# A change to a kernel

A Trainium2 kernel in raw Bass. Each change is traced through the code before it is run; then its result is given, and at the end why.

## The inputs

From the reference program:

~~~python
kernel_name = 'mk_vit_tower_d2_tok_img256_r4_19ad4b'
~~~

The reference program's inputs, by name, type and shape:

~~~text
x: float32 [2, 64, 64, 64]
L0_tok_conv1_w: float32 [16, 64]
L0_tok_conv1_b: float32 [16]
L0_tok_bn_gamma: float32 [16]
L0_tok_bn_beta: float32 [16]
L0_tok_bn_mean: float32 [16]
L0_tok_bn_var: float32 [16]
L0_tok_conv2_w: float32 [9, 16]
L0_tok_conv2_b: float32 [9]
L0_attn_Wq: float32 [64, 64]
L0_attn_bq: float32 [64]
L0_attn_Wk: float32 [64, 64]
L0_attn_bk: float32 [64]
L0_attn_Wv: float32 [64, 64]
L0_attn_bv: float32 [64]
L0_attn_beta: float32 [2]
L0_ffn_Wr: float32 [64, 8]
L0_ffn_W1s: float32 [64, 256]
L0_ffn_b1s: float32 [256]
L0_ffn_W2s: float32 [256, 64]
L0_ffn_b2s: float32 [64]
L0_ffn_W1p: float32 [8, 64, 256]
L0_ffn_b1p: float32 [8, 256]
L0_ffn_W2p: float32 [8, 256, 64]
L0_ffn_b2p: float32 [8, 64]
L1_attn_Wqkv: float32 [64, 192]
L1_attn_bqkv: float32 [192]
L1_ffn_ln1_w: float32 [64]
L1_ffn_ln2_w: float32 [64]
L1_ffn_wq: float32 [64, 64]
L1_ffn_wk: float32 [32, 64]
L1_ffn_wv: float32 [32, 64]
L1_ffn_wo: float32 [64, 64]
L1_ffn_router_w: float32 [8, 64]
L1_ffn_w1: float32 [8, 170, 64]
L1_ffn_w2: float32 [8, 64, 170]
L1_ffn_w3: float32 [8, 170, 64]
~~~

## The kernel

This version passes the check below. Parts that the changes do not touch are left out, as marked.

~~~python
from contextlib import ExitStack
import numpy as np
import concourse.bass as bass
from concourse import mybir
ALU = mybir.AluOpType
ACT = mybir.ActivationFunctionType
F32 = mybir.dt.float32
BF16 = mybir.dt.bfloat16
AX = mybir.AxisListType
P = 128
B = 2
C = 64
S = 64
N = C * S
NT = N // P
T = B * NT
QB = 512
NQ = N // QB
# ... lines 19 to 24 left out
NH, NKV, HD = 4, 2, 16
# ... lines 26 to 33 left out
    def sem(name):
        taken.append(nc.alloc_semaphore(prefix + name))
        return taken[-1]
    return sem
def involution_stage(nc, t, H):
# ... lines 39 to 41 left out
    with ExitStack() as ctx:
        sb = lambda n, s, d=F32: ctx.enter_context(nc.sbuf_tensor(n, s, d))
        ps = lambda n, s, d=F32: ctx.enter_context(nc.psum_tensor(n, s, d))
        sem = stage_semaphores(nc, ctx, "")
        rows = [sb(f"x_rows{i}", [P, B, NT, S + 2]) for i in range(3)]
# ... lines 47 to 58 left out
        zeroed = [sem(f"zeroed{i}") for i in range(3)]
# ... lines 60 to 67 left out
        with nc.Block() as block:
            @block.sync
            def _(sp):
# ... lines 71 to 74 left out
                sp.dma_start(xc[:, 0:N], t["x_chan"][:, 0:N]).then_inc(xc_in[0], 16)
                for im in range(B):
                    for i in (1, 0, 2):
                        if im == 0:
                            sp.wait_ge(zeroed[i], 1)
                        for half_p in range(2):
                            lo, hi = max(0, 1 - i), min(S, S + 1 - i)
                            src = t["x_rows"][half_p * S + lo + i - 1:half_p * S + hi + i - 1, im]
                            sp.dma_start(rows[i][half_p * S + lo:half_p * S + hi, im, :, 1:S + 1],
                                         src).then_inc(rows_in[im], 16)
                    if im == 0:
                        sp.dma_start(xc[:, N:2 * N], t["x_chan"][:, N:2 * N]).then_inc(xc_in[1], 16)
                for im in range(B):
                    sp.wait_ge(wd_ready, (im + 1) * half)
                    sp.dma_start(t["wd_dram"][:, im * N:(im + 1) * N], wd[:, im, :]).then_inc(wd_out, 16)
# ... lines 90 to 130 left out
            def taps(eng, step, prod, t0, t1):
                n = 0
                for im in range(B):
# ... lines 134 to 136 left out
                    for i in range(TAPS):
# ... lines 138 to 142 left out
                        eng.tensor_tensor(acc if i == 0 else prod[:, i % 2, :, :], x, w,
                                          ALU.mult).then_inc(step, 1)
                        n += 1
                        if i:
                            eng.wait_ge(step, n)
                            eng.tensor_tensor(acc, acc, prod[:, i % 2, :, :], ALU.add).then_inc(step, 1)
                            n += 1
            @block.gpsimd
            def _(pool):
                pool.memset(rows[2][:, :, :, :], 0.0).then_inc(zeroed[2], 1)
                taps(pool, g_step, prod_g, DVE_T, NT)
            @block.vector
            def _(dve):
                dve.memset(rows[1][:, :, :, 0:S + 2:S + 1], 0.0).then_inc(zeroed[1], 1)
                dve.memset(rows[0][:, :, :, :], 0.0).then_inc(zeroed[0], 1)
                dve.wait_ge(small_in, 64)
                dve.tensor_scalar(bn[:, 5:6], bn[:, 4:5], 1e-5, None, ALU.add).then_inc(bn_ready, 1)
# ... lines 160 to 163 left out
                dve.tensor_tensor(bn[:, 7:8], bn[:, 0:1], bn[:, 3:4], ALU.subtract).then_inc(bn_ready, 1)
                dve.wait_ge(bn_ready, 4)
                dve.scalar_tensor_tensor(out=bn[:, 7:8], in0=bn[:, 7:8], scalar=bn[:, 6:7], in1=bn[:, 2:3],
                                         op0=ALU.mult, op1=ALU.add).then_inc(bn_ready, 1)
                taps(dve, v_step, prod_v, 0, DVE_T)
def norm_stage(nc, name, H, XT, ident, centred, eps, gain=None, U=None, parts=None):
    turns = U is None
    G = 16
    NG = T // G
    with ExitStack() as ctx:
        sb = lambda n, s, d=F32: ctx.enter_context(nc.sbuf_tensor(name + n, s, d))
        sem = stage_semaphores(nc, ctx, name)
# ... lines 176 to 178 left out
        tr_ps = [ctx.enter_context(nc.psum_tensor(f"{name}tr_ps{i}", [C, G // 4, QB], F32)) for i in range(2)]
# ... lines 180 to 183 left out
        rest = sb("rest", [C, G * P]) if parts else None
        tokens = lambda g: slice(g * G * P, (g + 1) * G * P)
        with nc.Block() as block:
            @block.vector
            def _(dve):
                n = 0
                for g in range(NG + 2 if parts else NG + 1):
                    k = g % 2
                    if g < NG:
                        x = H[:, g * G:(g + 1) * G, :]
                        if centred:
                            dve.tensor_reduce(st[:, 0, k, :], x, AX.X, ALU.add).then_inc(v_step, 1)
                            dve.wait_ge(v_step, n + 1)
                            dve.tensor_scalar(st[:, 0, k, :], st[:, 0, k, :], -1.0 / C, None,
                                              ALU.mult).then_inc(v_step, 1)
# ... lines 199 to 202 left out
                            dve.tensor_tensor(xc[:, k, :, :], x,
                                              st[:, 0, k, :].unsqueeze(2).broadcast_to([P, G, C]),
                                              ALU.add).then_inc(xc_ready, 1)
                    if 0 < g <= NG:
                        k = (g - 1) % 2
                        dve.wait_ge(sq_ready, g)
                        dve.tensor_reduce(st[:, 1, k, :], sq[:, k, :, :], AX.X, ALU.add).then_inc(v_step, 1)
                        dve.wait_ge(v_step, n + 1)
                        dve.tensor_scalar(st[:, 1, k, :], st[:, 1, k, :], 1.0 / C, eps, ALU.mult,
                                          ALU.add).then_inc(var_ready, 1)
# ... lines 213 to 220 left out
                        src = xc[:, k, :, :] if centred else H[:, (g - 1) * G:g * G, :]
                        dst = xc[:, k, :, :] if U is None else U[:, (g - 1) * G:g * G, :]
                        dve.tensor_tensor(dst, src,
                                          st[:, 3, k, :].unsqueeze(2).broadcast_to([P, G, C]),
                                          ALU.mult).then_inc(xn_ready, 1)
                    if parts and g >= 2:
# ... lines 227 to 231 left out
                        dve.scalar_tensor_tensor(
                            out=rest[:, :], in0=tr_ps[m % 2][:, :, :].rearrange("c a q -> c (a q)"),
                            scalar=1.0 if gain is None else gain, in1=hl[0:C, tokens(m)],
                            op0=ALU.mult, op1=ALU.subtract).then_inc(rest_ready, 1)
                        dve.wait_ge(mid_ready, m + 1)
                        dve.tensor_tensor(hl[C:2 * C, tokens(m)], rest[:, :], mh[0:C, tokens(m)],
                                          ALU.subtract).then_inc(low_ready, 1)
            @block.scalar
            def _(act):
                def copy_out(g):
                    act.wait_ge(transposed, g + 1)
                    out = parts[1][0:C, tokens(g)] if parts else XT[:, tokens(g)]
                    src = tr_ps[g % 2][:, :, :].rearrange("c a q -> c (a q)")
                    if gain is None:
                        act.activation(out, src, ACT.Copy).then_inc(xt_ready, 1)
                    else:
                        act.activation(out, src, ACT.Copy, scale=gain).then_inc(xt_ready, 1)
                    if parts:
                        act.wait_ge(rest_ready, g + 1)
                        act.activation(parts[0][0:C, tokens(g)], rest[:, :], ACT.Copy).then_inc(mid_ready, 1)
                for g in range(NG + 1):
                    if g < NG:
# ... lines 254 to 257 left out
                        src = xc[:, g % 2, :, :] if centred else H[:, g * G:(g + 1) * G, :]
                        act.activation(sq[:, g % 2, :, :], src, ACT.Square).then_inc(sq_ready, 1)
# ... lines 260 to 279 left out
M_ROW = 96
class AttentionShape:
    def __init__(self, causal, heads):
        self.causal, self.heads = causal, heads
        self.rows = heads * SUB
# ... lines 285 to 314 left out
    def _schedule(self):
# ... lines 316 to 322 left out
        while f < NQ * SUB:
# ... lines 324 to 340 left out
            at, _, kind = min((max(at, t), order, kind) for at, order, kind in ready)
# ... lines 342 to 390 left out
def attention_core(nc, ctx, name, sh, H, ident, identb, QT, KT, max_operands, V, mask, fin_rhs, ones):
    sb = lambda n, s, d=F32: ctx.enter_context(nc.sbuf_tensor(name + n, s, d))
    ps = lambda n, s, d=F32: ctx.enter_context(nc.psum_tensor(name + n, s, d))
    sem = stage_semaphores(nc, ctx, name + "core_")
    dt = QT.dtype
    heads, rows, halves, mr = sh.heads, sh.rows, sh.halves, sh.m_rows
# ... lines 397 to 401 left out
    max_ps = [ps(f"max_ps{i}", [P, QB]) for i in range(2)]
# ... lines 403 to 405 left out
    mx = sb("mx", [P, rows, NQ])
    nm = sb("nm", [P, 3, rows])
    nm_p = sb("nm_parts", [P, rows, mr], dt)
# ... lines 409 to 418 left out
    total_all = NQ * unit_steps
    v_image = NQ * ((5 if mr > 1 else 0) + SUB)
    f_all, n_all = NQ * SUB, NQ * halves
    turned = fin_ps[0:mr, :] if dt == F32 else fin_ps[0:mr, :].bitcast(BF16)
    def tensor(pe, im):
        turned_before = read_before = 0
        for step, j, i in sh.steps:
            q = sh.order[j]
            if step == "m":
# ... lines 428 to 432 left out
                for a, (qs, ks, k_rows) in enumerate(max_operands):
                    mm = pe.matmul(max_ps[n % 2][:, 0:keys], qs[0:k_rows, h, q0:q0 + P],
                                   ks[0:k_rows, sh.kv(h), c * QB:c * QB + keys], start=(a == 0),
                                   stop=a == len(max_operands) - 1 and not diagonal)
                if diagonal:
                    mm = pe.matmul(max_ps[n % 2][:, keys - P:keys], identb[:, :], mask[:, 0, :],
                                   start=False, stop=True)
                mm.then_inc(max_mm, 1)
            elif step == "u":
# ... lines 442 to 447 left out
                for a, (h, k) in enumerate(pair):
                    mm = pe.matmul(exp_ps[n % 2][:, a, c0:QB], KT[0:k_exp, sh.kv(h), k * P:(k + 1) * P],
                                   QT[0:k_exp, h, q * QB + c0:(q + 1) * QB], start=True, stop=not diagonal)
# ... lines 451 to 454 left out
            elif step == "p":
                pe.wait_ge(exp_done, im * sh.unit_all + sh.unit_first[j] + (i + 1) * PU)
                if i == 0 and j > 0:
                    pe.wait_ge(o_copied, im * NQ + j)
                for u in range(i * PU, (i + 1) * PU):
                    pair, c0, _ = sh.units[j][u]
                    n = sh.unit_first[j] + u
                    for a, (h, k) in enumerate(pair):
                        row = sh.sum_rows * (h if sh.causal else a)
                        mm = pe.matmul(o_ps[row:row + sh.sum_rows, c0:QB], V[:, k, sh.kv(h), :],
# ... lines 465 to 467 left out
            elif step == "n":
                pe.wait_ge(nm_ready, im * NQ + j + 1)
# ... lines 470 to 477 left out
            elif step == "f":
                if i == 0:
                    pe.wait_ge(o_copied, im * NQ + j + 1)
# ... lines 481 to 511 left out
    def vector(dve, im):
# ... lines 513 to 518 left out
        for step, j, i in sh.steps:
            q = sh.order[j]
            if step == "m":
# ... lines 522 to 524 left out
                dve.tensor_reduce(mx[:, h * SUB + s, c:c + 1], max_ps[n % 2][:, 0:keys], AX.X,
                                  ALU.max).then_inc(max_read, 1)
            elif step == "c":
                dve.wait_ge(max_read, im * sh.max_all + sh.max_first[j + 1])
                tiles = mx[:, :, 0:sh.chunks(q)]
                if mr == 1:
                    dve.tensor_reduce(nm_p[:, :, 0], tiles, AX.X, ALU.max, negate=True).then_inc(nm_ready, 1)
                    dve.wait_ge(nm_ready, im * NQ + j + 1)
                else:
                    own_step(dve.tensor_reduce(nm[:, 0, :], tiles, AX.X, ALU.max, negate=True))
                    own_step(dve.tensor_copy(nm_p[:, :, 0], nm[:, 0, :]))
                    own_step(dve.tensor_tensor(nm[:, 1, :], nm[:, 0, :], nm_p[:, :, 0], ALU.subtract))
                    own_step(dve.tensor_copy(nm_p[:, :, 1], nm[:, 1, :]))
                    own_step(dve.tensor_tensor(nm[:, 2, :], nm[:, 1, :], nm_p[:, :, 1], ALU.subtract))
                    dve.tensor_copy(nm_p[:, :, 2], nm[:, 2, :]).then_inc(nm_ready, 1)
            elif step == "n":
                dve.wait_ge(nm_turned, im * n_all + j * halves + i + 1)
                hs = slice(i * heads // halves, (i + 1) * heads // halves)
                dve.tensor_copy(QT[M_ROW:M_ROW + mr, hs, q * QB:(q + 1) * QB],
                                turned[:, 0:per * P].rearrange("m (h t) -> m h t", t=QB)
                                ).then_inc(nm_rows, 1)
            elif step == "f":
# ... lines 547 to 550 left out
                if heads == 1:
                    h_tile = H[:, bass.ds(im * NT + (q * SUB + i), 1), :]
                    dve.scalar_tensor_tensor(out=h_tile, in0=fin[:, :, 0:C], scalar=rec[:, 0:1], in1=h_tile,
                                             op0=ALU.mult, op1=ALU.add).then_inc(fin_read, 1)
                else:
                    dve.wait_ge(head_step, (im * f_all + n + 1) * 3)
                    dve.tensor_tensor(scaled[:, n % 2, :, :], fin[:, :, 0:C],
                                      rec[:, :].unsqueeze(2).broadcast_to([P, heads, C]),
                                      ALU.mult).then_inc(fin_read, 1)
    def heads_onto_h(pool, im):
        for step, j, i in sh.steps:
# ... lines 562 to 568 left out
            pool.tensor_tensor(tile[:, 0:2, :], tile[:, 0:2, :], tile[:, 2:4, :], ALU.add).then_inc(head_step, 1)
            pool.wait_ge(head_step, count(1))
            pool.tensor_tensor(tile[:, 0, :], tile[:, 0, :], tile[:, 1, :], ALU.add).then_inc(head_step, 1)
            pool.wait_ge(head_step, count(2))
            pool.tensor_tensor(h_tile, h_tile, tile[:, 0:1, :], ALU.add).then_inc(head_step, 1)
            pool.wait_ge(head_step, count(3))
    def sum_of_units(pool, im):
        for step, j, i in sh.steps:
# ... lines 577 to 581 left out
            if i == 1:
                if j >= 2:
                    pool.wait_ge(fin_mm, im * f_all + (j - 1) * SUB)
                pool.tensor_tensor(block_sum, probs[:, (n - 1) % NP, :, :], probs[:, n % NP, :, :],
                                   ALU.add).then_inc(total_step, 1)
            else:
                pool.wait_ge(total_step, im * total_all + j * unit_steps + i - 1)
                pool.tensor_tensor(block_sum, block_sum, probs[:, n % NP, :, :], ALU.add).then_inc(total_step, 1)
    return tensor, scalar, vector, sum_of_units if heads == 1 else heads_onto_h, head_step, exp_ps, max_ps
def attention0_stage(nc, t, H, XT, ident, identb):
    sh = AttentionShape(causal=False, heads=1)
    with ExitStack() as ctx:
        sb = lambda n, s, d=F32: ctx.enter_context(nc.sbuf_tensor("at0_" + n, s, d))
        sem = stage_semaphores(nc, ctx, "at0_")
        QT, KT = sb("QT", [P, 1, N]), sb("KT", [P, 1, N])
# ... lines 597 to 603 stand in the diff
        w = sb("wqkv", [C, 3 * C])
        bias = sb("bias", [P, 2])
        beta = sb("beta", [P, 1])
        bv = sb("bias_v", [P, C])
        tensor, scalar, vector, sum_of_units, _, exp_ps, max_ps = attention_core(
            nc, ctx, "at0_", sh, H, ident, identb, QT, KT,
            [(QM[0], KM[0], P), (QM[1], KM[1], C + 16)], V, None, fin_rhs[:, :], ones[:, :])
# ... lines 611 to 617 stand in the diff
        with nc.Block() as block:
            @block.sync
            def _(sp):
                for im in range(B):
                    if im:
                        sp.wait_ge(v_mm, im * VG)
                    sp.dma_start(xb[:, :], XT[:, im * N:(im + 1) * N]).then_inc(x_in, 16)
                    if im == 0:
                        sp.dma_start(w[:, :], t["at0_w"]).then_inc(w_in, 16)
# ... lines 627 to 662 stand in the diff
                        if c >= 2:
                            pe.wait_ge(k_high, im * NQ + c - 1)
                            pe.wait_ge(q_ready, im * NQ + c - 1)
# ... lines 666 to 679 stand in the diff
                    pe.wait_ge(q_copy, im * NQ + NQ)
# ... lines 681 to 690 stand in the diff
                        cols = slice(c * QB, (c + 1) * QB)
                        keys = exp_ps[c % 2][C:2 * C, 0, :]
                        act.activation(KT[0:C, 0, cols], keys, ACT.Identity, bias=bias[C:2 * C, 1:2]).then_inc(k_ready, 1)
                        act.activation(KM[0][C:2 * C, 0, cols], keys, ACT.Identity,
                                       bias=bias[C:2 * C, 1:2]).then_inc(k_high, 1)
                        act.activation(QM[0][0:C, 0, cols], QT[0:C, 0, cols], ACT.Copy).then_inc(q_high, 1)
                        act.activation(QM[1][0:C, 0, cols], QT[0:C, 0, cols], ACT.Copy).then_inc(q_copy, 1)
                    scalar(act, im)
            def split(dve, im, c):
                cols = slice(c * QB, (c + 1) * QB)
                dve.wait_ge(k_ready, im * NQ + c + 1)
                dve.tensor_copy(KM[0][0:C, 0, cols], KT[0:C, 0, cols]).then_inc(k_split, 1)
                dve.wait_ge(q_high, im * NQ + c + 1)
                dve.tensor_tensor(QM[0][C:2 * C, 0, cols], QT[0:C, 0, cols], QM[0][0:C, 0, cols],
                                  ALU.subtract).then_inc(q_split, 1)
# ... lines 706 to 723 stand in the diff
                        dve.wait_ge(qk_mm, im * NQ + c + 1)
                        dve.tensor_scalar(QT[0:C, 0, cols], exp_ps[c % 2][0:C, 0, :],
# ... lines 726 to 738 stand in the diff
    HQK = NH + NKV
    GT = 8
    NG = NT // GT
    with ExitStack() as ctx:
        sb = lambda n, s, d=F32: ctx.enter_context(nc.sbuf_tensor("at1_" + n, s, d))
        sem = stage_semaphores(nc, ctx, "at1_")
        QT, KT = sb("QT", [P, NH, N], BF16), sb("KT", [P, NKV, N], BF16)
        V = sb("V", [P, NT, NKV, 32])
        xb = sb("x_image", [C, 2, GT * P])
        w = sb("wqkv", [C, P])
        wo = sb("wo", [P, NH * (C + 1)])
        mask = sb("mask", [P, 2, P], BF16)
        cos, sin = sb("cos", [P, NT, HD // 2]), sb("sin", [P, NT, HD // 2])
        qk = sb("qk", [P, GT, HQK, HD])
        rot = sb("rot", [P, GT, HQK, HD])
# ... lines 754 to 756 left out
        tensor, scalar, vector, heads_onto_h, head_step, exp_ps, max_ps = attention_core(
            nc, ctx, "at1_", sh, U, ident, identb, QT, KT, [(QT, KT, M_ROW)], V, mask, wo[:, :], None)
        w_in, x_in, filled = sem("w_in"), [sem("x_in0"), sem("x_in1")], sem("filled")
        qkv_mm, qk_ready, v_ready, rope = sem("qkv_mm"), sem("qk_ready"), sem("v_ready"), sem("rope")
# ... lines 761 to 764 left out
        TURN = [(QA, QT, slice(0, 2), lambda: exp_ps[0][:, 0, :]), (QA, QT, slice(2, 4), lambda: exp_ps[0][:, 1, :]),
                (KA, KT, slice(0, 2), lambda: exp_ps[1][:, 0, :])]
# ... lines 767 to 770 left out
        def spread(copy, slots, dst, src_heads, done):
            for p, slots_of_part in enumerate(slots):
                for s in slots_of_part:
                    ins = copy(dst[:, :, :, s, :], part[:, p, :, src_heads, :])
            ins.then_inc(done, 1)
        with nc.Block() as block:
            @block.sync
            def _(sp):
                for n in range(B * NG):
                    if n >= 2:
                        sp.wait_ge(qkv_mm, (n - 1) * CG)
                    sp.dma_start(xb[:, n % 2, :], XT[:, n * GT * P:(n + 1) * GT * P]).then_inc(x_in[n % 2], 16)
                    if n == 0:
                        for dst, src in loads:
                            sp.dma_start(dst, src).then_inc(w_in, 16)
            @block.gpsimd
            def _(pool):
                pool.memset(V[:, :, :, HD:32], 0.0).then_inc(filled, 1)
                pool.wait_ge(filled, 1)
                pool.memset(V[:, :, :, HD:HD + 1], 1.0).then_inc(filled, 1)
                pool.wait_ge(filled, 2)
                pool.memset(KT[M_ROW:M_ROW + sh.m_rows, :, :], 1.0).then_inc(filled, 1)
                pool.wait_ge(filled, 3)
                with pool.Fori(0, B) as im:
                    heads_onto_h(pool, im)
# ... lines 796 to 802 stand in the diff
                        for c in range(g * CG, (g + 1) * CG):
                            if c >= 2:
                                pe.wait_ge(qk_ready, im * NG * CG + (c - 1))
                                pe.wait_ge(v_ready, im * NG * CG + (c - 1))
                            for i in range(SUB):
                                k = (c % CG) * SUB + i
                                mm = pe.matmul(max_ps[c % 2][:, i * P:(i + 1) * P],
                                               xb[:, g % 2, k * P:(k + 1) * P], w[:, :], start=True, stop=True)
                            mm.then_inc(qkv_mm, 1)
                    project(0)
                    for g in range(NG):
                        if g + 1 < NG:
                            project(g + 1)
                        pe.wait_ge(qa_ready, im * NG + g + 1)
                        pe.wait_ge(ka_ready, im * NG + g + 1)
                        for c in range(g * CG, (g + 1) * CG):
                            for part_no, (src, _, heads, bank) in enumerate(TURN):
                                n = c * len(TURN) + part_no
                                if n >= len(TURN):
                                    pe.wait_ge(turned_out, im * TURNS + n - len(TURN) + 1)
                                for h in range(2):
                                    for i in range(SUB):
                                        mm = pe.transpose(
                                            bank().bitcast(BF16)[0:M_ROW, (h * SUB + i) * P:(h * SUB + i + 1) * P],
                                            src[:, (c % CG) * SUB + i, heads.start + h, :, :]
                                            .rearrange("p s d -> p (s d)"), identb[:, :])
# ... lines 829 to 834 stand in the diff
                with act.Fori(0, B) as im:
                    def projected_out(g):
                        for c in range(g * CG, (g + 1) * CG):
                            act.wait_ge(qkv_mm, im * NG * CG + (c + 1))
                            src = max_ps[c % 2][:, :].rearrange("p (i h d) -> p i h d", i=SUB, d=HD)
                            tiles = slice((c % CG) * SUB, (c % CG + 1) * SUB)
                            act.activation(qk[:, tiles, 0:NH, :], src[:, :, 0:NH, :], ACT.Copy, scale=HD ** -0.5)
                            act.activation(qk[:, tiles, NH:HQK, :], src[:, :, NH:HQK, :],
                                           ACT.Copy).then_inc(qk_ready, 1)
                            act.activation(V[:, c * SUB:(c + 1) * SUB, :, 0:HD],
                                           src[:, :, HQK:HQK + NKV, :], ACT.Copy).then_inc(v_ready, 1)
                    projected_out(0)
                    for g in range(NG):
                        act.wait_ge(parts_ready, im * NG + g + 1)
                        if g + 1 < NG:
# ... lines 850 to 853 left out
                        for c in range(g * CG, (g + 1) * CG):
                            for part_no, (_, dst, heads, bank) in enumerate(TURN):
                                act.wait_ge(turned, im * TURNS + c * len(TURN) + part_no + 1)
                                act.activation(dst[0:M_ROW, heads, c * QB:(c + 1) * QB],
                                               bank().bitcast(BF16)[0:M_ROW, :]
# ... lines 859 to 861 left out
            def _(dve):
                dve.wait_ge(w_in, 16 * len(loads))
                half = HD // 2
                dve.sem_inc(head_step, 6)
                with dve.Fori(0, B) as im:
                    for g in range(NG):
                        dve.wait_ge(qk_ready, im * NG * CG + (g + 1) * CG)
                        tiles = slice(g * GT, (g + 1) * GT)
                        table = lambda x: x[:, tiles, :].unsqueeze(2).broadcast_to([P, GT, HQK, half])
# ... lines 871 to 878 left out
                        step(dve.tensor_tensor(rlo, lo, table(cos), ALU.mult))
                        step(dve.tensor_tensor(tmp[:, :, :, :], hi, table(sin), ALU.mult))
                        step(dve.tensor_tensor(rlo, rlo, tmp[:, :, :, :], ALU.subtract))
                        step(dve.tensor_tensor(rhi, hi, table(cos), ALU.mult))
                        step(dve.tensor_tensor(tmp[:, :, :, :], lo, table(sin), ALU.mult))
                        step(dve.tensor_tensor(rhi, rhi, tmp[:, :, :, :], ALU.add))
# ... lines 885 to 889 left out
                        step(dve.tensor_tensor(r, r, part[:, 0, :, :, :], ALU.subtract))
                        step(dve.tensor_copy(part[:, 1, :, :, :], r))
                        step(dve.tensor_tensor(r, r, part[:, 1, :, :, :], ALU.subtract))
# ... lines 893 to 898 left out
def split_weights_stage(nc, name, sets):
    with ExitStack() as ctx:
        sem = stage_semaphores(nc, ctx, name)
        most = max(src.shape[1] for src, _ in sets)
        whole = ctx.enter_context(nc.sbuf_tensor(name + "w_whole", [2 * C, len(sets), most], F32))
        rest = ctx.enter_context(nc.sbuf_tensor(name + "w_rest", [2 * C, len(sets), most], F32))
        loaded = [sem(f"w_loaded{n}") for n in range(len(sets))]
        high, left, middle, low = sem("w_high"), sem("w_left"), sem("w_middle"), sem("w_low")
        upper, lower = slice(0, C), slice(C, 2 * C)
        with nc.Block() as block:
            @block.sync
            def _(sp):
                for n, (src, _) in enumerate(sets):
                    for rows in (upper, lower):
                        sp.dma_start(whole[rows, n, 0:src.shape[1]], src).then_inc(loaded[n], 16)
            @block.scalar
            def _(act):
                for n, (src, (hh, mm, lh)) in enumerate(sets):
                    k = src.shape[1]
                    act.wait_ge(loaded[n], 32)
                    act.activation(hh[:, 0:k], whole[:, n, 0:k], ACT.Copy).then_inc(high, 1)
                for n, (src, (hh, mm, lh)) in enumerate(sets):
                    k = src.shape[1]
                    act.wait_ge(left, n + 1)
                    act.activation(mm[:, 0:k], rest[:, n, 0:k], ACT.Copy).then_inc(middle, 1)
                act.wait_ge(middle, len(sets))
            @block.vector
            def _(dve):
                for n, (src, (hh, mm, lh)) in enumerate(sets):
                    k = src.shape[1]
                    dve.wait_ge(high, n + 1)
                    dve.tensor_tensor(rest[:, n, 0:k], whole[:, n, 0:k], hh[:, 0:k],
                                      ALU.subtract).then_inc(left, 1)
                    dve.tensor_copy(lh[lower, 0:k], hh[lower, 0:k]).then_inc(low, 1)
                for n, (src, (hh, mm, lh)) in enumerate(sets):
                    k = src.shape[1]
                    dve.wait_ge(middle, n + 1)
                    dve.tensor_tensor(lh[upper, 0:k], rest[upper, n, 0:k], mm[upper, 0:k],
                                      ALU.subtract).then_inc(low, 1)
                dve.wait_ge(low, 2 * len(sets))
def hidden_plan(experts, size):
    plan, blocks = [], 0
    for k in range(-(-experts * size // P)):
        touched = range(k * P // size, min(experts, -(-(k + 1) * P // size)))
        plan.append([(e, blocks + i, e * size >= k * P, (e + 1) * size <= (k + 1) * P)
                     for i, e in enumerate(touched)])
        blocks += len(touched)
    return plan, blocks
def moe_stage(nc, name, t, H, parts, ident, size, shared, gated, denom_eps):
# ... lines 948 to 953 left out
    with ExitStack() as ctx:
        sb = lambda n, s, d=F32: ctx.enter_context(nc.sbuf_tensor(name + n, s, d))
        ps = lambda n, s, d=F32: ctx.enter_context(nc.psum_tensor(name + n, s, d))
        sem = stage_semaphores(nc, ctx, name)
# ... lines 958 to 977 left out
        rank_in, w_in, logits_mm = sem("rank_in"), sem("w_in"), sem("logits_mm")
# ... lines 979 to 989 left out
        with nc.Block() as block:
            @block.sync
            def _(sp):
                sp.dma_start(rank[:, :], t["rank"].broadcast_to([P, NE])).then_inc(rank_in, 16)
                for dst, src in loads:
                    sp.dma_start(dst, t[name + src]).then_inc(w_in, 16)
# ... lines 996 to 1001 left out
            def _(pe):
# ... lines 1003 to 1008 left out
                pe.wait_ge(w_in, 16 * len(loads))
# ... lines 1010 to 1019 left out
                with pe.Fori(0, NB) as nb:
                    def up_products(k):
                        if k >= UP:
                            pe.wait_ge(hid_ready, nb * HT + k - UP + 1)
                        for a, w in enumerate([w1, w3] if gated else [w1]):
# ... lines 1025 to 1086 left out
            def _(pool):
                with pool.Fori(0, NB) as nb:
# ... lines 1089 to 1091 left out
                    pool.tensor_tensor(w(0, 4), w(0, 4), w(4, 4), ALU.add).then_inc(mix_step, 1)
                    pool.wait_ge(mix_step, nb * last_mix + 2)
                    pool.tensor_tensor(w(0, 2), w(0, 2), w(2, 2), ALU.add).then_inc(mix_step, 1)
                    pool.wait_ge(mix_step, nb * last_mix + 3)
                    pool.tensor_tensor(weighted[:, :, 0, :], weighted[:, :, 0, :], weighted[:, :, 1, :],
                                       ALU.add).then_inc(mix_step, 1)
                    pool.wait_ge(mix_step, nb * last_mix + 4)
                    if shared:
                        pool.wait_ge(sh_read, nb + 2)
                        pool.tensor_tensor(weighted[:, :, 0, :], weighted[:, :, 0, :], shared_out[:, :, :],
                                           ALU.add).then_inc(mix_step, 1)
                        pool.wait_ge(mix_step, nb * last_mix + 5)
                    pool.tensor_tensor(H[:, blk, :], H[:, blk, :], weighted[:, :, 0, :],
                                       ALU.add).then_inc(mix_step, 1)
            @block.vector
            def _(dve):
# ... lines 1108 to 1151 left out
                with dve.Fori(0, NB) as nb:
                    if gated:
                        for k in range(HT):
                            dve.wait_ge(act_done, nb * HT + k + 1)
                            hidden_free(dve, nb, k)
                            dve.tensor_tensor(hid[:, k % HB, :], act_out[:, k % 2, :], up[k % UP][:, 1, :],
                                              ALU.mult).then_inc(hid_ready, 1)
# ... lines 1159 to 1162 left out
                    for s in range(SUB):
                        dve.wait_ge(down_done, nb * SUB + s + 1)
                        dve.tensor_tensor(weighted[:, s, :, :], down[s][:, :, :],
                                          gate[:, bass.ds(nb * SUB + s, 1), 0:NE]
                                          .rearrange("p t e -> p (t e)").unsqueeze(2)
                                          .broadcast_to([P, NE, C]), ALU.mult).then_inc(down_read, 1)
def linear_attention_stage(nc, t, H, XT):
    NBL = 2 * NQ
    with ExitStack() as ctx:
        sb = lambda n, s, d=F32: ctx.enter_context(nc.sbuf_tensor("lin_" + n, s, d))
        ps = lambda n, s, d=F32: ctx.enter_context(nc.psum_tensor("lin_" + n, s, d))
        sem = stage_semaphores(nc, ctx, "lin_")
# ... lines 1175 to 1188 left out
        w_in, proj, q_ready, k_ready, kv_ready, kd_ready, qd_ready = (
            sem(n) for n in ("w_in", "proj", "q_ready", "k_ready", "kv_ready", "kd_ready", "qd_ready"))
        scored, pr_ready, st_mm, st_ready, out_mm, out_read, zeroed = (
            sem(n) for n in ("scored", "pr_ready", "st_mm", "st_ready", "out_mm", "out_read", "zeroed"))
        loads = [(w[:, :], t["lin_w"]), (b_qk[:, :], t["lin_b_qk"]), (b_kv[:, :], t["lin_b_kv"].broadcast_to([P, 2 * C])),
                 (decay[:, :], t["lin_decay"]), (q_decay[:, :], t["lin_q_decay"].broadcast_to([C, P])),
                 (k_decay[:, :], t["lin_k_decay"])]
        first = lambda n: (n % B) * N + (n // B) * QB
        with nc.Block() as block:
            @block.sync
            def _(sp):
                for dst, src in loads:
                    sp.dma_start(dst, src).then_inc(w_in, 16)
            @block.tensor
            def _(pe):
                pe.wait_ge(w_in, 16 * len(loads))
# ... lines 1205 to 1246 left out
            def _(act):
                act.wait_ge(w_in, 16 * len(loads))
# ... lines 1249 to 1261 left out
            def _(dve):
                dve.memset(state[:, :, 0, :], 0.0).then_inc(zeroed, 1)
                dve.wait_ge(zeroed, 1)
                dve.wait_ge(w_in, 16 * len(loads))
                for n in range(NBL + 2):
                    if n < NBL:
# ... lines 1268 to 1270 left out
                        dve.tensor_scalar(q_t[:, n % BUFS, :], qk_ps[0:C, n % 2, :], b_qk[0:C, :], C ** -0.5, ALU.add,
                                          ALU.mult).then_inc(q_ready, 1)
                        dve.tensor_tensor(kv[:, n % BUFS, :, :], kv_ps[:, n % 2, :, :],
                                          b_kv[:, :].unsqueeze(1).broadcast_to([P, SUB, 2 * C]),
                                          ALU.add).then_inc(kv_ready, 1)
                        dve.wait_ge(q_ready, n + 1)
                        dve.tensor_tensor(qd_t[:, n % BUFS, :].rearrange("c (i q) -> c i q", i=SUB),
                                          q_t[:, n % BUFS, :].rearrange("c (i q) -> c i q", i=SUB),
                                          q_decay[:, :].unsqueeze(1).broadcast_to([C, SUB, P]),
                                          ALU.mult).then_inc(qd_ready, 1)
                    if 1 <= n <= NBL:
# ... lines 1282 to 1285 left out
                        dve.tensor_tensor(pr[:, m % 2, :, :], sc_ps[:, :, :],
                                          decay[:, :].unsqueeze(1).broadcast_to([P, SUB, P]),
                                          ALU.mult).then_inc(pr_ready, 1)
                        dve.wait_ge(st_mm, m + 1)
                        for i in range(SUB):
                            c = (m // B) * SUB + i
                            ins = dve.scalar_tensor_tensor(out=state[:, m % B, c + 1, :], in0=state[:, m % B, c, :],
                                                           scalar=float(ALPHA ** P), in1=st_ps[:, i, :],
                                                           op0=ALU.mult, op1=ALU.add)
                            if i < SUB - 1:
                                ins.then_inc(zeroed, 1)
                                dve.wait_ge(zeroed, m * (SUB - 1) + i + 2)
                        ins.then_inc(st_ready, 1)
                    if n >= 2:
# ... lines 1300 to 1302 left out
                        dve.tensor_tensor(H[:, tile:tile + SUB, :], H[:, tile:tile + SUB, :], out_ps[:, :, :],
                                          ALU.add).then_inc(out_read, 1)
def tower(nc, t, out, stages=99, only=None):
    with ExitStack() as ctx:
        sb = lambda n, s, d=F32: ctx.enter_context(nc.sbuf_tensor(n, s, d))
        H = sb("H", [P, T, C])
# ... lines 1309 to 1352 left out
def final_stages(nc, t, H, ident, identb, out):
    flat = lambda x: x[:, :, :].rearrange("p t f -> p (t f)")
    with ExitStack() as ctx:
        U = ctx.enter_context(nc.sbuf_tensor("U", [P, T, C], F32))
        gains = ctx.enter_context(nc.sbuf_tensor("gains", [C, 2], F32))
        gains_in, h_out, h_in, summed, u_out = (
            ctx.enter_context(nc.semaphore(n)) for n in ("gains_in", "h_out", "h_in", "summed", "u_out"))
# ... lines 1360 to 1373 left out
            norm_stage(nc, "rms2_", U, None, ident, False, 1e-6, gain=gains[:, 1:2], parts=XT)
            moe_stage(nc, "moe1_", t, U, XT, ident, F1, 0, True, 1e-9)
        with nc.Block() as block:
            @block.sync
            def _(sp):
                sp.dma_start(flat(H), t["h_dram"]).then_inc(h_in, 16)
                sp.wait_ge(summed, 1)
                sp.dma_start(out, flat(U)).then_inc(u_out, 16)
                sp.wait_ge(u_out, 16)
            @block.vector
            def _(dve):
                dve.wait_ge(h_in, 16)
                dve.tensor_tensor(flat(U), flat(U), flat(H), ALU.add).then_inc(summed, 1)
def bias_table():
# ... lines 1388 to 1393 stand in the diff
    return {"lin_decay": np.where(between >= 0, ALPHA ** np.maximum(between, 0), 0.0).astype(np.float32),
            "lin_q_decay": (ALPHA ** (n + 1)).astype(np.float32)[None],
            "lin_k_decay": (ALPHA ** (P - 1 - n)).astype(np.float32)[:, None]}
def rotary_tables():
    inv = 1.0 / 10000.0 ** (np.arange(0, HD, 2, dtype=np.float32) / HD)
    angle = np.outer(np.arange(N, dtype=np.float32), inv).reshape(NT, P, HD // 2).transpose(1, 0, 2)
    return {"at1_cos": np.cos(angle), "at1_sin": np.sin(angle)}
def causal_masks():
    n = np.arange(P)
    after = (n[None, :] > n[:, None]) * np.float32(NEG)
    return np.stack([after, after.T], 1).astype(mybir.dt.np(BF16))
def output_rows(wo):
    a = np.zeros((NH, 32, NH, C + 1), np.float32)
    for h in range(NH):
        a[h, :HD, h, :C] = wo[:, h * HD:(h + 1) * HD].T
        a[h, HD, h, C] = 1
    return a.reshape(P, NH * (C + 1))
def joined_units(w):
    w = w.reshape(C, -1)
    return np.pad(w, ((0, 0), (0, -w.shape[1] % P)))
def expert_rows(w2):
    plan, blocks = hidden_plan(*w2.shape[:2])
    a = np.zeros((blocks, P, C), np.float32)
    for k, tile in enumerate(plan):
        for e, n, _, _ in tile:
            first, last = max(e * w2.shape[1], k * P), min((e + 1) * w2.shape[1], (k + 1) * P)
            a[n, first - k * P:last - k * P] = w2[e, first - e * w2.shape[1]:last - e * w2.shape[1]]
    return a.transpose(1, 0, 2)
def layouts(i):
    f = lambda n: np.asarray(i[n])
    x = f("x")
    a = {
        "x_rows": x.reshape(B, NT, 2, S, S).transpose(2, 3, 0, 1, 4),
        "x_chan": x.reshape(B, C, N).transpose(1, 0, 2).reshape(C, B * N),
        "conv1T": f("L0_tok_conv1_w").T,
        "conv2T": f("L0_tok_conv2_w").T,
        "bn": np.stack([f("L0_tok_conv1_b"), f("L0_tok_bn_gamma"), f("L0_tok_bn_beta"),
                        f("L0_tok_bn_mean"), f("L0_tok_bn_var")], 1),
        "conv2_b": f("L0_tok_conv2_b")[:, None],
        "ident": np.eye(P, dtype=np.float32),
# ... lines 1434 to 1441 stand in the diff
        "moe0_w2": expert_rows(np.concatenate([f("L0_ffn_W2s")[None], f("L0_ffn_W2p")])),
        "moe0_b1": np.concatenate([f("L0_ffn_b1s")[None], f("L0_ffn_b1p")]).reshape(-1, P).T,
        "moe0_b2": np.concatenate([f("L0_ffn_b2p"), f("L0_ffn_b2s")[None]]),
        "lin_w": f("L1_attn_Wqkv"),
        "lin_b_qk": f("L1_attn_bqkv")[:2 * C, None],
        "lin_b_kv": f("L1_attn_bqkv")[None, C:],
        **decay_tables(),
        "gains": np.stack([f("L1_ffn_ln1_w"), f("L1_ffn_ln2_w")], 1),
        "at1_w": np.concatenate([f("L1_ffn_wq"), f("L1_ffn_wk"), f("L1_ffn_wv")]).T,
        "at1_wo": output_rows(f("L1_ffn_wo")),
        **rotary_tables(),
        "causal_mask": causal_masks(),
        "moe1_router": f("L1_ffn_router_w").T,
        "moe1_w1": joined_units(f("L1_ffn_w1").transpose(2, 0, 1)),
# ... lines 1456 to 1458 left out
    a["x_rows"] = a["x_rows"].reshape(P, B, NT, S)
    return {k: np.ascontiguousarray(v) for k, v in a.items()}
def kernel(**inputs):
# ... lines 1462 to 1465 left out
    t = {n: nc.dram_tensor(n + "_dram", a.shape, mybir.dt.from_np(a.dtype), kind="ExternalInput").ap()
         for n, a in arrays.items()}
    t["h_dram"] = nc.dram_tensor("h_scratch", (P, T * C), F32, kind="Internal").ap()
    t["wd_dram"] = nc.dram_tensor("wd_scratch", (TAPS, B * N), F32, kind="Internal").ap()
    out = nc.dram_tensor("out_0_dram", (P, T * C), F32, kind="ExternalOutput").ap()
# ... lines 1471 to 1473 left out
    return got.reshape(P, B, NT, C).transpose(1, 2, 0, 3).reshape(B, N, C)
~~~

## The check

Each version is built for the chip and then run in the instruction-level simulator with its race detector on. The run must end, and the outputs must be finite and agree with the reference within bounds. A version can fail by a data race, a semaphore race, a deadlock, NaN or inf, wrong values, a read of memory that it has not written, or a refusal by the build. The simulator fills memory that was never written with NaN and refuses most reads of bytes that still belong to an earlier tile.

## Change 1, to the kernel above

~~~diff
--- before.py
+++ after.py
@@ -597,7 +597,9 @@
         V = sb("V", [P, NT, 1, C])
         QM = [sb(f"q_max{i}", [P, 1, N], BF16) for i in range(2)]
         KM = [sb(f"k_max{i}", [P, 1, N], BF16) for i in range(2)]
-        table_low = [sb(f"table_low{i}", [P, N], BF16) for i in range(2)]
+        table = sb("table", [P, N // (P // 4)])
+        rest = sb("table_rest", [P, N // (P // 4)])
+        high, low = (sb(n, [P, N // (P // 4)], BF16) for n in ("table_high", "table_low"))
         fin_rhs = sb("ident_twice", [P, C])
         ones = sb("ones", [P, 1])
         xb = sb("x_image", [C, N])
@@ -611,7 +613,7 @@
         w_in, x_in, zeroed, table_in = sem("w_in"), sem("x_in"), sem("zeroed"), sem("table_in")
         qk_mm, k_ready, q_ready, v_mm, v_ready = (sem("qk_mm"), sem("k_ready"), sem("q_ready"),
                                                   sem("v_mm"), sem("v_ready"))
-        beta_ready, table_high, table_done = sem("beta_ready"), sem("table_high"), sem("table_done")
+        table_step, q_rows_in, k_rows_in = sem("table_step"), sem("q_rows_in"), sem("k_rows_in")
         k_high, q_high, q_split, k_split = sem("k_high"), sem("q_high"), sem("q_split"), sem("k_split")
         q_copy = sem("q_copy")
         VG = NT // 8
@@ -627,36 +629,26 @@
                         for half in (0, C):
                             sp.dma_start(bias[half:half + C, :], t["at0_b"]).then_inc(w_in, 16)
                             sp.dma_start(fin_rhs[half:half + C, :], t["ident"][0:C, 0:C]).then_inc(w_in, 16)
-                        sp.dma_start(beta[C:C + 4, :], t["at0_beta"]).then_inc(w_in, 16)
+                        sp.dma_start(beta[:, :], t["at0_beta"]).then_inc(table_in, 16)
+                        sp.dma_start(table[:, :], t["at0_table"]).then_inc(table_in, 16)
                         sp.dma_start(bv[:, :], t["at0_bv"].broadcast_to([P, C])).then_inc(w_in, 16)
-                        sp.wait_ge(zeroed, 2)
-                        sp.dma_start(QT[C:C + 4, 0, :], t["at0_table"]).then_inc(table_in, 16)
-                        sp.dma_start(KT[C:C + 4, 0, :], t["at0_table"]).then_inc(table_in, 16)
-                        sp.wait_ge(table_high, 4)
-                        rows = lambda x, i: x[C + 4 * i:C + 4 * i + 4, :]
-                        q_rows, k_rows = QM[1][:, 0, :], KM[1][:, 0, :]
-                        for dst, src in ((rows(q_rows, 1), rows(q_rows, 0)), (rows(q_rows, 2), table_low[0][C:C + 4, :]),
-                                         (rows(q_rows, 3), table_low[0][C:C + 4, :]),
-                                         (rows(k_rows, 1), table_low[1][C:C + 4, :]), (rows(k_rows, 2), rows(k_rows, 0)),
-                                         (rows(k_rows, 3), table_low[1][C:C + 4, :])):
-                            sp.dma_start(dst, src).then_inc(table_done, 16)
+                        sp.dma_start(KT[C:M_ROW + 1, 0, :], t["at0_k_rows"]).then_inc(k_rows_in, 16)
+                        sp.dma_start(KM[1][C:C + 16, 0, :], t["at0_k_parts"]).then_inc(k_rows_in, 16)
+                        sp.wait_ge(zeroed, 1)
+                        sp.wait_ge(table_step, 4)
+                        for dst, row, src in ((QT, 0, table), (QM[1], 0, high), (QM[1], 4, high),
+                                              (QM[1], 8, low), (QM[1], 12, low)):
+                            sp.dma_start(dst[C + row:C + row + 4, 0, :].rearrange("r (c n) -> r c n", c=P // 4),
+                                         src[:, :].rearrange("(r c) n -> r c n", r=4)).then_inc(q_rows_in, 16)
             @block.gpsimd
             def _(pool):
                 pool.memset(QT[C:M_ROW, 0, :], 0.0).then_inc(zeroed, 1)
-                pool.wait_ge(zeroed, 1)
-                pool.memset(KT[C:M_ROW, 0, :], 0.0).then_inc(zeroed, 1)
-                pool.wait_ge(zeroed, 2)
-                pool.memset(KT[M_ROW:M_ROW + 1, 0, :], 1.0).then_inc(zeroed, 1)
-                pool.wait_ge(zeroed, 3)
                 pool.memset(ones[:, :], 1.0).then_inc(zeroed, 1)
                 with pool.Fori(0, B) as im:
                     sum_of_units(pool, im)
             @block.tensor
             def _(pe):
-                pe.wait_ge(w_in, 16 * 7)
-                pe.wait_ge(zeroed, 4)
-                pe.wait_ge(beta_ready, 1)
-                pe.wait_ge(table_done, 16 * 6)
+                pe.wait_ge(w_in, 16 * 6)
                 with pe.Fori(0, B) as im:
                     pe.wait_ge(x_in, im * 16 + 16)
                     for c in range(NQ):
@@ -666,14 +658,15 @@
                         x = xb[:, c * QB:(c + 1) * QB]
                         pe.matmul(exp_ps[c % 2][:, 0, :], w[:, 0:2 * C], x, start=True,
                                   stop=True).then_inc(qk_mm, 1)
-                    for g in range(VG):
-                        if g >= 2:
-                            pe.wait_ge(v_ready, im * VG + g - 1)
-                        for k in range(8):
-                            j = g * 8 + k
-                            mm = pe.matmul(max_ps[g % 2][:, k * C:(k + 1) * C], xb[:, j * P:(j + 1) * P],
-                                           w[:, 2 * C:3 * C], start=True, stop=True)
-                        mm.then_inc(v_mm, 1)
+                        if c % 2:
+                            g = c // 2
+                            if g >= 2:
+                                pe.wait_ge(v_ready, im * VG + g - 1)
+                            for k in range(8):
+                                j = g * 8 + k
+                                mm = pe.matmul(max_ps[g % 2][:, k * C:(k + 1) * C], xb[:, j * P:(j + 1) * P],
+                                               w[:, 2 * C:3 * C], start=True, stop=True)
+                            mm.then_inc(v_mm, 1)
                     pe.wait_ge(k_ready, im * NQ + NQ)
                     pe.wait_ge(q_ready, im * NQ + NQ)
                     pe.wait_ge(k_high, im * NQ + NQ)
@@ -681,10 +674,13 @@
                     pe.wait_ge(q_split, im * NQ + NQ)
                     pe.wait_ge(k_split, im * 2 * NQ + 2 * NQ)
                     pe.wait_ge(v_ready, im * VG + VG)
+                    pe.wait_ge(zeroed, 2)
+                    pe.wait_ge(q_rows_in, 16 * 5)
+                    pe.wait_ge(k_rows_in, 16 * 2)
                     tensor(pe, im)
             @block.scalar
             def _(act):
-                act.wait_ge(w_in, 16 * 7)
+                act.wait_ge(w_in, 16 * 6)
                 with act.Fori(0, B) as im:
                     for c in range(NQ):
                         act.wait_ge(q_ready, im * NQ + c + 1)
@@ -706,18 +702,23 @@
                 dve.wait_ge(k_split, im * 2 * NQ + 2 * c + 1)
                 dve.tensor_tensor(KM[1][0:C, 0, cols], KT[0:C, 0, cols], KM[0][0:C, 0, cols],
                                   ALU.subtract).then_inc(k_split, 1)
+            def values_out(dve, im, g):
+                dve.wait_ge(v_mm, im * VG + g + 1)
+                dve.tensor_tensor(V[:, g * 8:(g + 1) * 8, 0, 0:C],
+                                  max_ps[g % 2][:, :].rearrange("p (k c) -> p k c", c=C),
+                                  bv[:, :].unsqueeze(1).broadcast_to([P, 8, C]),
+                                  ALU.add).then_inc(v_ready, 1)
             @block.vector
             def _(dve):
                 dve.wait_ge(table_in, 32)
-                dve.wait_ge(w_in, 16 * 7)
-                dve.tensor_scalar(QT[C:C + 4, 0, :], QT[C:C + 4, 0, :], beta[C:C + 4, 0:1], None,
-                                  ALU.mult).then_inc(beta_ready, 1)
-                dve.wait_ge(beta_ready, 1)
-                for i, (high, whole) in enumerate(((QM[1], QT), (KM[1], KT))):
-                    dve.tensor_copy(high[C:C + 4, 0, :], whole[C:C + 4, 0, :]).then_inc(table_high, 1)
-                    dve.wait_ge(table_high, 2 * i + 1)
-                    dve.tensor_tensor(table_low[i][C:C + 4, :], whole[C:C + 4, 0, :], high[C:C + 4, 0, :],
-                                      ALU.subtract).then_inc(table_high, 1)
+                dve.tensor_scalar(table[:, :], table[:, :], beta[:, 0:1], None, ALU.mult).then_inc(table_step, 1)
+                dve.wait_ge(table_step, 1)
+                dve.tensor_copy(high[:, :], table[:, :]).then_inc(table_step, 1)
+                dve.wait_ge(table_step, 2)
+                dve.tensor_tensor(rest[:, :], table[:, :], high[:, :], ALU.subtract).then_inc(table_step, 1)
+                dve.wait_ge(table_step, 3)
+                dve.tensor_copy(low[:, :], rest[:, :]).then_inc(table_step, 1)
+                dve.wait_ge(w_in, 16 * 6)
                 with dve.Fori(0, B) as im:
                     for c in range(NQ):
                         cols = slice(c * QB, (c + 1) * QB)
@@ -726,13 +727,9 @@
                                           bias[0:C, 0:1], C ** -0.5, ALU.add, ALU.mult).then_inc(q_ready, 1)
                         if c:
                             split(dve, im, c - 1)
+                        if c % 2 == 0 and c or c == NQ - 1:
+                            values_out(dve, im, (c - 1) // 2)
                     split(dve, im, NQ - 1)
-                    for g in range(VG):
-                        dve.wait_ge(v_mm, im * VG + g + 1)
-                        dve.tensor_tensor(V[:, g * 8:(g + 1) * 8, 0, 0:C],
-                                          max_ps[g % 2][:, :].rearrange("p (k c) -> p k c", c=C),
-                                          bv[:, :].unsqueeze(1).broadcast_to([P, 8, C]),
-                                          ALU.add).then_inc(v_ready, 1)
                     vector(dve, im)
 def attention1_stage(nc, t, U, XT, ident, identb):
     sh = AttentionShape(causal=True, heads=NH)
@@ -796,7 +793,6 @@
             @block.tensor
             def _(pe):
                 pe.wait_ge(w_in, 16 * len(loads))
-                pe.wait_ge(filled, 3)
                 with pe.Fori(0, B) as im:
                     def project(g):
                         pe.wait_ge(x_in[g % 2], (im * (NG // 2) + g // 2) * 16 + 16)
@@ -829,6 +825,7 @@
                                 mm.then_inc(turned, 1)
                     pe.wait_ge(turned_out, im * TURNS + TURNS)
                     pe.wait_ge(v_ready, im * NG * CG + NG * CG)
+                    pe.wait_ge(filled, 3)
                     tensor(pe, im)
             @block.scalar
             def _(act):
@@ -1388,6 +1385,14 @@
     n = np.arange(N, dtype=np.float64)
     return np.stack([f(2 * np.pi * n / period) for period in (24.0, 720.0) for f in (np.cos, np.sin)]
                     ).astype(np.float32)
+def key_bias_rows():
+    table = bias_table()
+    low_type = mybir.dt.np(BF16)
+    high = table.astype(low_type)
+    low = (table - high.astype(np.float32)).astype(low_type)
+    rows = np.zeros((M_ROW + 1 - C, N), np.float32)
+    rows[0:4], rows[-1] = table, 1
+    return {"at0_k_rows": rows, "at0_k_parts": np.concatenate([high, low, high, low])}
 def decay_tables():
     n = np.arange(P, dtype=np.float64)
     between = n[None, :] - n[:, None]
@@ -1434,8 +1439,9 @@
         "at0_w": np.concatenate([f("L0_attn_Wq").T, f("L0_attn_Wk").T, f("L0_attn_Wv").T], 1),
         "at0_b": np.stack([f("L0_attn_bq"), f("L0_attn_bk")], 1),
         "at0_bv": f("L0_attn_bv")[None],
-        "at0_beta": np.repeat(f("L0_attn_beta"), 2)[:, None],
-        "at0_table": bias_table(),
+        "at0_beta": np.repeat(f("L0_attn_beta"), P // 2)[:, None],
+        "at0_table": bias_table().reshape(P, -1),
+        **key_bias_rows(),
         "rank": np.arange(NE, 0, -1, dtype=np.float32)[None],
         "moe0_router": f("L0_ffn_Wr"),
         "moe0_w1": joined_units(np.concatenate([f("L0_ffn_W1s")[None], f("L0_ffn_W1p")]).transpose(1, 0, 2)),
~~~

### Trace

1. Hunks in order.
 - Tiles: `table_low` pair goes. `table` and `rest` [128, 128] F32, `high` and `low` [128, 128] BF16 arrive.
 - Semaphores: `table_step`, `q_rows_in`, `k_rows_in` replace `beta_ready`, `table_high`, `table_done`.
 - SP: `beta` and `table` load on `table_in`; `KT` and `KM[1]` bias rows come from DRAM; five SBUF-to-SBUF copies fill rows of `QT` and `QM[1]`.
 - Pool: the `KT` memsets and the waits between memsets go.
 - PE: V groups (`max_ps`) interleave with the Q/K products (`exp_ps`); waits move to just before `tensor(pe, im)`.
 - ACT: `w_in` count 7 to 6. DVE: the table chain on 128 partitions; `values_out` inside the c loop.
 - attention1: `filled` wait moves down. Host: `key_bias_rows`, reshaped table, repeated beta.

2. Shapes. N = 64*64 = 4096, P//4 = 32, so N//32 = 128. `bias_table().reshape(P, -1)` turns (4, 4096) into (128, 128): row r lies on partitions 32r to 32r+31, 128 tokens each. `np.repeat(beta, P // 2)` puts beta[0] on partitions 0-63 (rows 0, 1) and beta[1] on 64-127, the pairs that `repeat(.., 2)` gave before. `rows` is (96+1-64, 4096) = (33, 4096), matching `KT[C:M_ROW + 1, 0, :]`; rows 4 to 31 are zero and the last is one, which replaces both KT memsets. `at0_k_parts` stacks 4x4 = 16 bf16 rows for a bf16 destination, so the SP DMA casts nothing. Key order high, low, high, low equals the old copies; query order high, high, low, low does too.

3. Load counts. On `w_in`: `w` 1, `bias` 2, `fin_rhs` 2, `bv` 1, six in all, 96 = 16*6 in PE, ACT and DVE. `table_in`: two DMAs, 32. `k_rows_in`: two, 32. `q_rows_in`: five, 80. Every wait asks for the full sum.

4. DVE chain: scale to 1, copy to `high` after 1, `rest` after 2, `low` after 3, step 4. Each dependent read has a wait on its writer. `rest` is F32 and rounds into `low`, the same bits as before. SP's `wait_ge(table_step, 4)` precedes all reads of `table`, `high`, `low`, which nobody writes later.

5. Can `zeroed` reach 1 by the `ones` memset first, now that Pool does not wait between? Each Q7 core takes instructions in order and an instruction completes when all eight cores are done, so the QT memset cannot complete after the next one. SP's DMA into `QT[64:68]` therefore follows the memset of `QT[64:96]`. The two memsets touch different tensors. PE waits for `zeroed` 2, so `ones` is covered as well.

6. Do PE waits cover every bias row before the attention? `q_rows_in` 80 and `k_rows_in` 32 stand directly before `tensor(pe, im)`. The projection reads only `w` and `xb`. `KT[0:C]`, `KM[1][0:C]`, `QM[1][0:C]` writes by ACT and DVE are on partitions 0-63, the DMAs on 64-96; no overlap. Row 96 of `QT` is written by the vector step "n", outside both memset and DMA.

7. PE and DVE interleave, NQ = 8, VG = 4. V groups run at c = 1, 3, 5, 7 as g = 0, 1, 2, 3. DVE's test gives `values_out` at c = 2, 4, 6, 7 with (c-1)//2 = 0, 1, 2, 3. All four appear once.
 PE c=5 (g=2) asks `v_ready` 1, given at DVE c=2, which needs `qk_mm` 3 (PE c=2) and `v_mm` 1 (PE c=1). PE c=7 (g=3) asks `v_ready` 2, given at DVE c=4, which needs `qk_mm` 5 and `v_mm` 2. DVE c=7 needs `v_mm` 4, issued by PE after `qk_mm` 8 and without anything from DVE c=7. No cycle.
 SP blocks on `table_step` 4, which precedes DVE's loop, so image 1's load is not stuck.

8. Bank reuse. g=2 writes `max_ps[0]` after `v_ready` 1, g=3 writes `max_ps[1]` after 2: readers are done. At im = 1, c = 1 writes `max_ps[0]` earlier than before, with no new wait. The last max read of image 0 precedes DVE's `nm_ready` ("c" waits `max_read`), and PE waits `nm_ready` at its last "n" step, so it is ordered. `V` is rewritten only after `v_mm` 5, raised behind all image-0 products, and matmuls complete in order. `xb` reload waits `v_mm` 4, after the last Q/K product too.

9. The five copies: is the source legal? `src[:, :].rearrange("(r c) n -> r c n", r=4)` has steps of 32 rows, 1 row, 1 element. "DMA: Bandwidth & Descriptors" warns that an SBUF-side pattern whose non-leading dim steps whole partitions mis-addresses, the DGE taking the partition from dim 0. As written, c = 1 would read 128 elements further in partition 32r, beyond `table`. Unlike the page's `(k p) f -> p k f`, here r and c are adjacent and in order: 32 rows times 32 counts fold exactly into one leading dim of 128 partitions, and the destination's (c n) folds into 4096. Folded, both sides enumerate the same 16384 elements in the same order. Whether the fold is made is not printed. This stays the open risk; unfolded, it would read other tiles or unwritten bytes.

10. attention1: `filled` 3 now precedes `tensor`. Before that ACT writes `V[.., 0:HD]` and `KT[0:M_ROW]`; Pool writes `V[.., HD:32]` and KT from row 96. Bytes are disjoint, and PE reads both only after the wait. The lines left out between 754 and 770 hold other set-up and are not judged.

11. Weighing: counts, orders, banks and layouts agree. The riskiest new access is the copy source of step 9; its order closes by `sp.wait_ge(table_step, 4)` and its elements match when r and c fold. If that source is taken by dim 0 alone, an unwritten or foreign read comes first. The forecast is a pass, with that reservation.

Verdict before the run: it passes the check (chance of passing: 64 in 100).

### Result

The version was refused by the build.

~~~text
AssertionError: Cannot rearrange SBTensorHandle or PSumTensorHandle across different partitions
  line 1477, in kernel: tower(nc, t, out)
  line 1331, in tower: attention0_stage(nc, t, H, XT, ident, identb)
  line 621, in attention0_stage: @block.sync
  line 642, in _: src[:, :].rearrange("(r c) n -> r c n", r=4)).then_inc(q_rows_in, 16)
~~~

## Trying a fix

Step 9 named this source. Line 642 splits the 128 partitions of `table`, `high` and `low` into r=4 and c=32, which the build forbids on SBUF before any fold. The repair can regroup partitions elsewhere: DRAM scratch allows the same split and keeps both shapes [4, 32, 128].

~~~diff
--- before.py
+++ after.py
@@ -615,4 +615,5 @@
                                                   sem("v_mm"), sem("v_ready"))
         table_step, q_rows_in, k_rows_in = sem("table_step"), sem("q_rows_in"), sem("k_rows_in")
+        table_out = sem("table_out")
         k_high, q_high, q_split, k_split = sem("k_high"), sem("q_high"), sem("q_split"), sem("k_split")
         q_copy = sem("q_copy")
@@ -637,8 +638,12 @@
                         sp.wait_ge(zeroed, 1)
                         sp.wait_ge(table_step, 4)
-                        for dst, row, src in ((QT, 0, table), (QM[1], 0, high), (QM[1], 4, high),
-                                              (QM[1], 8, low), (QM[1], 12, low)):
+                        whole_d, high_d, low_d = t["bias_whole_dram"], t["bias_high_dram"], t["bias_low_dram"]
+                        for dst, src in ((whole_d, table), (high_d, high), (low_d, low)):
+                            sp.dma_start(dst, src[:, :]).then_inc(table_out, 16)
+                        sp.wait_ge(table_out, 16 * 3)
+                        for dst, row, src in ((QT, 0, whole_d), (QM[1], 0, high_d), (QM[1], 4, high_d),
+                                              (QM[1], 8, low_d), (QM[1], 12, low_d)):
                             sp.dma_start(dst[C + row:C + row + 4, 0, :].rearrange("r (c n) -> r c n", c=P // 4),
-                                         src[:, :].rearrange("(r c) n -> r c n", r=4)).then_inc(q_rows_in, 16)
+                                         src.rearrange("(r c) n -> r c n", r=4)).then_inc(q_rows_in, 16)
             @block.gpsimd
             def _(pool):
@@ -1474,4 +1479,7 @@
     t["h_dram"] = nc.dram_tensor("h_scratch", (P, T * C), F32, kind="Internal").ap()
     t["wd_dram"] = nc.dram_tensor("wd_scratch", (TAPS, B * N), F32, kind="Internal").ap()
+    for part, dtype in (("whole", F32), ("high", BF16), ("low", BF16)):
+        t[f"bias_{part}_dram"] = nc.dram_tensor(f"bias_{part}_scratch", (P, N // (P // 4)), dtype,
+                                                kind="Internal").ap()
     out = nc.dram_tensor("out_0_dram", (P, T * C), F32, kind="ExternalOutput").ap()
     tower(nc, t, out)
~~~

The split now falls on DRAM, where no partition exists, and the SBUF side keeps its partitions in dim 0. Three writes raise `table_out` to 48 before any scratch read; five reads still raise `q_rows_in` to 80. One semaphore and three DRAM tensors are added, with no SBUF space. The remaining risk is a fault hidden behind the refusal, such as the interleaved V groups or the `zeroed` count of 1. Chance of passing: 80 in 100.

The patched version failed with a data race.

~~~text
RaceCondition: Serialization hazard (Pool instruction with Q7 core 0 writing SBUF partitions 64-79 then Pool instruction with Q7 core 4 writing SBUF partitions 64-79): the earlier instruction is Pool instruction #41 and engine Pool is only synchronized with Pool instructions through #40 when the current instruction issues; two Q7 cores both reading, or both writing, the same 16 SBUF partitions at the same time can corrupt data and hang the Pool engine (seen on trn2 hardware). Make the Pool engine wait for the earlier instruction's completion before it issues the current one.
Earlier instruction:
I-663 :  PL Memset out=[dt.float32@at0_QT_set+262144:[[4096, 32], [1, 4096]]] mode=Const constant=0  update:S[at0_zeroed]++1
Current instruction:
I-664 :  PL Memset out=[dt.float32@at0_ones_set:[[1, 128], [1, 1]]] mode=Const constant=1065353216  update:S[at0_zeroed]++1
~~~

### A second try, on top of the first

The rearrange refusal is gone; the first cause held, and a fault it hid now shows. Cores are counted from an operand's start partition. I-663 clears `QT[C:M_ROW]` from partition 64, so core 0 writes 64-79. I-664 fills `ones` from partition 0, so core 4 writes 64-79 too. Different tensors do not help, and program order does not join the cores. I-663 is Pool instruction #41, while Pool is synchronized only through #40. The change removed `pool.wait_ge(zeroed, 1)` along with the `KT` memsets, and step 5 wrongly let instruction order stand in for it. Pool must wait for the first increment before the `ones` memset. Swapping the memsets would leave the same overlap. The `attention1_stage` memsets keep their waits.

~~~diff
--- before.py
+++ after.py
@@ -649,4 +649,5 @@
             def _(pool):
                 pool.memset(QT[C:M_ROW, 0, :], 0.0).then_inc(zeroed, 1)
+                pool.wait_ge(zeroed, 1)
                 pool.memset(ones[:, :], 1.0).then_inc(zeroed, 1)
                 with pool.Fori(0, B) as im:
~~~

Pool now issues the `ones` memset only after the `QT` memset has completed, so cores 0 and 4 cannot both write partitions 64-79. The wait is met by Pool's own earlier increment, so it adds no cycle, and the totals of 1 and 2 stay. After `ones`, the unit sums likely start at partition 0 as well, as before the change. What remains is a later fault in the interleaved V groups or the scratch copies. Chance of passing: 85 in 100.

The patched version passed the check.

The run confirms both repairs together under the check; it was not run on a chip. The patch cures both faults. It gives up the direct SBUF-to-SBUF copies, which now go through DRAM scratch with a wait on SP; Pool again waits before it fills `ones`, as it did before the change. The forecast that the unit sums start at partition 0 rests on lines left out. The interleaved V groups ran only with the rest.

## Why change 1 failed

The builder's own rule decides, and it comes from the message. The Trainium skill's "DMA: Bandwidth & Descriptors" gives a related one: do the blocking with separate DMAs or on the DRAM side. Before the change each row copy kept its partitions whole. The second rule, also the checker's: a Pool instruction waits for an earlier one when, in the two, different Q7 cores would both read, or both write, the same 16 partitions. The removed Pool waits protected that.

On a chip. The build refuses this version, so no program exists and nothing reaches a chip.

The trace in hindsight. Step 9 quoted the deciding operand and the page's warning, then set the warning aside on the ground that r and c "fold exactly into one leading dim". Nothing printed folds them, and the builder judges the rearrange call itself, before any pattern could be folded. The printed code and that page were enough to doubt the copy; the refusal itself is known from the message. The step's "32 rows times 32 counts" is also miscounted: 128 partitions are 4 groups of 32. Step 9 foresaw mis-addressing if unfolded, not a refusal, and step 11 still forecast a pass.

Step 5 asked only in which order the two increments arrive, and the runs do not refute that answer. Its remark that "the two memsets touch different tensors" missed the hazard that the first patched run showed, which goes by partitions and cores. "GPSIMD Engine Reference" says that a core starts the next instruction when it has finished its share of the last, so order within each core does not hold one core back for another. That one memset starts at partition 64 and the other at 0 was in the code; that cores are counted from the operand's start came with the message. For the same reason step 11's "counts, orders, banks and layouts agree" is false as to the order of the two memsets.

The counts of steps 2, 3 and 7 hold on recount. The patched version keeps them and passes.

To carry over. When a change in raw Bass rearranges an SBUF or PSUM tensor (an `SBTensorHandle` or `PSumTensorHandle`), check whether the pattern goes across partitions, as a split of dim 0 does; if it does, expect a refusal by the builder even where the rows are adjacent and in order. For a DMA, regroup on the DRAM side or with separate DMAs. When it removes a wait between two Pool instructions, work out from the start partitions of their operands whether two different cores would both read, or both write, the same 16 partitions; different tensors do not rule that out.
